# Scratch-arena size given a module-level constant, and the loop-local index in the source-degree one-hot step renamed

A Trainium2 kernel in raw Bass, reviewed for correctness before it was run.

## The reference

~~~python
import numpy as np
import jax
import jax.numpy as jnp
def _softmax(x, axis=-1):
    return jax.nn.softmax(x, axis=axis)
def _gelu(x):
    return jax.nn.gelu(x, approximate=True)
def _silu(x):
    return jax.nn.silu(x)
def _sigmoid(x):
    return jax.nn.sigmoid(x)
def _layernorm(x, axis=-1, eps=1e-05):
    m = jnp.mean(x, axis=axis, keepdims=True)
    v = jnp.var(x, axis=axis, keepdims=True)
    return (x - m) / jnp.sqrt(v + eps)
def _scatter_add(tgt, idx, src, axis=0):
    return tgt.at[idx].add(src)
def _segment_sum(src, seg, n):
    return jax.ops.segment_sum(src, seg, n)
kernel_name = 'mk_gnn_preln_d4_gnn_r16_358d30'
def setup_inputs(seed: int=0):
    np.random.seed(seed)
    _w = jnp.asarray
    def _rec_inputs():
        import jax
        import jax.numpy as jnp
        _gk = jax.random.key(seed)
        x = -0.0005121 + 1.001 * jax.random.normal(jax.random.fold_in(_gk, 1), (3125, 64), jnp.float32)
        src = jax.random.randint(jax.random.fold_in(_gk, 2), (100000,), 0, 3125, jnp.int32)
        dst = jax.random.randint(jax.random.fold_in(_gk, 3), (100000,), 0, 3125, jnp.int32)
        _o = jnp.argsort(dst, stable=True)
        src = src[_o]
        dst = dst[_o]
        edge_attr_64 = -8.16379e-05 + 0.999858 * jax.random.normal(jax.random.fold_in(_gk, 12), (100000, 64), jnp.float32)
        return (x, src, dst, edge_attr_64)
    x, src, dst, edge_attr_64 = _rec_inputs()
    def _L0_gnn_setup():
        import jax, jax.numpy as jnp
        import numpy as np
        N_NODES = 3125
        N_EDGES = 37500
        D = 64
        H = 4
        L = 4
        NEG_SLOPE = 0.2
        def _gat_layer(h, src_e, dst_e, W, al, ar, b):
            fs = (h @ W).reshape(N_NODES, H, D)
            el = jnp.einsum('nhd,hd->nh', fs, al)
            er = jnp.einsum('nhd,hd->nh', fs, ar)
            e = jax.nn.leaky_relu(el[src_e] + er[dst_e], NEG_SLOPE)
            m = jax.ops.segment_max(e, dst_e, num_segments=N_NODES)
            m = jax.lax.stop_gradient(m)
            ex = jnp.exp(e - m[dst_e])
            denom = jax.ops.segment_sum(ex, dst_e, num_segments=N_NODES)
            alpha = ex / denom[dst_e]
            msg = alpha[:, :, None] * fs[src_e]
            rst = jax.ops.segment_sum(msg, dst_e, num_segments=N_NODES)
            rst = rst + b.reshape(1, H, D)
            return rst.sum(axis=1)
        key = jax.random.key(seed)
        ks = jax.random.split(key, 9)
        feat = jax.random.normal(ks[0], (N_NODES, D), dtype=jnp.float32)
        src = jax.random.randint(ks[1], (N_EDGES,), 0, N_NODES, dtype=jnp.int32)
        dst = jax.random.randint(ks[2], (N_EDGES,), 0, N_NODES, dtype=jnp.int32)
        Ws = jax.random.normal(ks[3], (L, D, H * D), dtype=jnp.float32) / np.sqrt(D)
        attn_l = jax.random.normal(ks[4], (L, H, D), dtype=jnp.float32) / np.sqrt(D)
        attn_r = jax.random.normal(ks[5], (L, H, D), dtype=jnp.float32) / np.sqrt(D)
        gat_bias = jax.random.normal(ks[6], (L, H * D), dtype=jnp.float32) * 0.02
        h_bias = jax.random.normal(ks[7], (D,), dtype=jnp.float32) * 0.02
        return {'feat': feat, 'src': src, 'dst': dst, 'Ws': Ws, 'attn_l': attn_l, 'attn_r': attn_r, 'gat_bias': gat_bias, 'h_bias': h_bias}
    _L0_gnn_all = _L0_gnn_setup()
    _L0_gnn_in = {k: v for k, v in _L0_gnn_all.items() if k in ('Ws', 'attn_l', 'attn_r', 'gat_bias', 'h_bias')}
    del _L0_gnn_all
    def _L1_gnn_setup():
        import jax, jax.numpy as jnp
        import numpy as np
        N, D = (6250, 64)
        E, DE = (100000, 64)
        MSG_H, MSG_OUT = (128, 64)
        NODE_H = 128
        LN_EPS = 1e-05
        key = jax.random.key(seed)
        ks = jax.random.split(key, 10)
        def glorot(k, shape):
            fan_in = shape[0]
            return jax.random.normal(k, shape, jnp.float32) / jnp.sqrt(jnp.float32(fan_in))
        return {'nodes': jax.random.normal(ks[0], (N, D), jnp.float32), 'edges': jax.random.normal(ks[1], (E, DE), jnp.float32), 'senders': jax.random.randint(ks[2], (E,), 0, N, jnp.int32), 'receivers': jax.random.randint(ks[3], (E,), 0, N, jnp.int32), 'msg_W1': glorot(ks[4], (2 * D + DE, MSG_H)), 'msg_b1': jnp.zeros((MSG_H,), jnp.float32), 'msg_W2': glorot(ks[5], (MSG_H, MSG_OUT)), 'msg_b2': jnp.zeros((MSG_OUT,), jnp.float32), 'node_W1': glorot(ks[6], (D + MSG_OUT, NODE_H)), 'node_b1': jnp.zeros((NODE_H,), jnp.float32), 'node_W2': glorot(ks[7], (NODE_H, D)), 'node_b2': jnp.zeros((D,), jnp.float32), 'ln_scale': jnp.ones((D,), jnp.float32), 'ln_offset': jnp.zeros((D,), jnp.float32)}
    _L1_gnn_all = _L1_gnn_setup()
    _L1_gnn_in = {k: v for k, v in _L1_gnn_all.items() if k in ('msg_W1', 'msg_b1', 'msg_W2', 'msg_b2', 'node_W1', 'node_b1', 'node_W2', 'node_b2', 'ln_scale', 'ln_offset')}
    del _L1_gnn_all
    def _L2_gnn_setup():
        import jax, jax.numpy as jnp
        import numpy as np
        N_NODES = 6250
        N_EDGES = 75000
        H = 64
        L = 3
        BN_EPS = 1e-05
        key = jax.random.key(seed)
        ks = jax.random.split(key, 6)
        scale = 1.0 / np.sqrt(H)
        x = jax.random.normal(ks[0], (N_NODES, H), jnp.float32)
        edge_index = jax.random.randint(ks[1], (2, N_EDGES), 0, N_NODES)
        Wl = jax.random.normal(ks[2], (L, H, H), jnp.float32) * scale
        Wr = jax.random.normal(ks[3], (L, H, H), jnp.float32) * scale
        b = jnp.zeros((L, H), jnp.float32)
        gamma = jnp.ones((L, H), jnp.float32)
        beta = jnp.zeros((L, H), jnp.float32)
        Wp = jax.random.normal(ks[4], (H, L * H), jnp.float32) * (1.0 / np.sqrt(L * H))
        bp = jnp.zeros((H,), jnp.float32)
        return {'x': x, 'edge_index': edge_index, 'Wl': Wl, 'Wr': Wr, 'b': b, 'gamma': gamma, 'beta': beta, 'Wp': Wp, 'bp': bp}
    _L2_gnn_all = _L2_gnn_setup()
    _L2_gnn_in = {k: v for k, v in _L2_gnn_all.items() if k in ('Wl', 'Wr', 'b', 'gamma', 'beta', 'Wp', 'bp')}
    del _L2_gnn_all
    def _L3_gnn_setup():
        import jax, jax.numpy as jnp
        import numpy as np
        N_NODES = 6250
        N_EDGES = 100000
        D_IN = 64
        D_OUT = 64
        key = jax.random.key(seed)
        k1, k2, k3, k4 = jax.random.split(key, 4)
        x = jax.random.normal(k1, (N_NODES, D_IN), dtype=jnp.float32)
        W = jax.random.normal(k2, (D_OUT, D_IN), dtype=jnp.float32) * 0.1
        b = jax.random.normal(k3, (D_OUT,), dtype=jnp.float32) * 0.1
        edge_index = jax.random.randint(k4, (2, N_EDGES), 0, N_NODES, dtype=jnp.int64 if jax.config.jax_enable_x64 else jnp.int32)
        return {'x': x, 'W': W, 'b': b, 'edge_index': edge_index}
    _L3_gnn_all = _L3_gnn_setup()
    _L3_gnn_in = {k: v for k, v in _L3_gnn_all.items() if k in ('W', 'b')}
    del _L3_gnn_all
    return {'x': x, 'src': src, 'dst': dst, 'edge_attr_64': edge_attr_64, 'L0_gnn_Ws': _L0_gnn_in['Ws'], 'L0_gnn_attn_l': _L0_gnn_in['attn_l'], 'L0_gnn_attn_r': _L0_gnn_in['attn_r'], 'L0_gnn_gat_bias': _L0_gnn_in['gat_bias'], 'L0_gnn_h_bias': _L0_gnn_in['h_bias'], 'L1_gnn_msg_W1': _L1_gnn_in['msg_W1'], 'L1_gnn_msg_b1': _L1_gnn_in['msg_b1'], 'L1_gnn_msg_W2': _L1_gnn_in['msg_W2'], 'L1_gnn_msg_b2': _L1_gnn_in['msg_b2'], 'L1_gnn_node_W1': _L1_gnn_in['node_W1'], 'L1_gnn_node_b1': _L1_gnn_in['node_b1'], 'L1_gnn_node_W2': _L1_gnn_in['node_W2'], 'L1_gnn_node_b2': _L1_gnn_in['node_b2'], 'L1_gnn_ln_scale': _L1_gnn_in['ln_scale'], 'L1_gnn_ln_offset': _L1_gnn_in['ln_offset'], 'L2_gnn_Wl': _L2_gnn_in['Wl'], 'L2_gnn_Wr': _L2_gnn_in['Wr'], 'L2_gnn_b': _L2_gnn_in['b'], 'L2_gnn_gamma': _L2_gnn_in['gamma'], 'L2_gnn_beta': _L2_gnn_in['beta'], 'L2_gnn_Wp': _L2_gnn_in['Wp'], 'L2_gnn_bp': _L2_gnn_in['bp'], 'L3_gnn_W': _L3_gnn_in['W'], 'L3_gnn_b': _L3_gnn_in['b']}
def reference(x, src, dst, edge_attr_64, L0_gnn_Ws, L0_gnn_attn_l, L0_gnn_attn_r, L0_gnn_gat_bias, L0_gnn_h_bias, L1_gnn_msg_W1, L1_gnn_msg_b1, L1_gnn_msg_W2, L1_gnn_msg_b2, L1_gnn_node_W1, L1_gnn_node_b1, L1_gnn_node_W2, L1_gnn_node_b2, L1_gnn_ln_scale, L1_gnn_ln_offset, L2_gnn_Wl, L2_gnn_Wr, L2_gnn_b, L2_gnn_gamma, L2_gnn_beta, L2_gnn_Wp, L2_gnn_bp, L3_gnn_W, L3_gnn_b):
    import jax
    import jax.numpy as jnp
    def _L0_gnn_ref(feat, src, dst, Ws, attn_l, attn_r, gat_bias, h_bias):
        import jax, jax.numpy as jnp
        import numpy as np
        N_NODES = 3125
        N_EDGES = 37500
        D = 64
        H = 4
        L = 4
        NEG_SLOPE = 0.2
        def _gat_layer(h, src_e, dst_e, W, al, ar, b):
            fs = (h @ W).reshape(N_NODES, H, D)
            el = jnp.einsum('nhd,hd->nh', fs, al)
            er = jnp.einsum('nhd,hd->nh', fs, ar)
            e = jax.nn.leaky_relu(el[src_e] + er[dst_e], NEG_SLOPE)
            m = jax.ops.segment_max(e, dst_e, num_segments=N_NODES)
            m = jax.lax.stop_gradient(m)
            ex = jnp.exp(e - m[dst_e])
            denom = jax.ops.segment_sum(ex, dst_e, num_segments=N_NODES)
            alpha = ex / denom[dst_e]
            msg = alpha[:, :, None] * fs[src_e]
            rst = jax.ops.segment_sum(msg, dst_e, num_segments=N_NODES)
            rst = rst + b.reshape(1, H, D)
            return rst.sum(axis=1)
        loops = jnp.arange(N_NODES, dtype=src.dtype)
        src_e = jnp.concatenate([src, loops])
        dst_e = jnp.concatenate([dst, loops])
        h = feat
        for i in range(L):
            h = _gat_layer(h, src_e, dst_e, Ws[i], attn_l[i], attn_r[i], gat_bias[i])
        return h + h_bias
    def _L1_gnn_ref(nodes, edges, senders, receivers, msg_W1, msg_b1, msg_W2, msg_b2, node_W1, node_b1, node_W2, node_b2, ln_scale, ln_offset):
        import jax, jax.numpy as jnp
        import numpy as np
        N, D = (6250, 64)
        E, DE = (100000, 64)
        MSG_H, MSG_OUT = (128, 64)
        NODE_H = 128
        LN_EPS = 1e-05
        x = jnp.concatenate([nodes[senders], nodes[receivers], edges], axis=-1)
        h = jax.nn.relu(x @ msg_W1 + msg_b1)
        messages = jax.nn.relu(h @ msg_W2 + msg_b2)
        agg = jax.ops.segment_sum(messages, receivers, num_segments=nodes.shape[0])
        y = jnp.concatenate([nodes, agg], axis=-1)
        y = jax.nn.relu(y @ node_W1 + node_b1)
        y = y @ node_W2 + node_b2
        mean = jnp.mean(y, axis=-1, keepdims=True)
        var = jnp.var(y, axis=-1, keepdims=True)
        y = (y - mean) * jax.lax.rsqrt(var + LN_EPS) * ln_scale + ln_offset
        return nodes + y
    def _L2_gnn_ref(x, edge_index, Wl, Wr, b, gamma, beta, Wp, bp):
        import jax, jax.numpy as jnp
        import numpy as np
        N_NODES = 6250
        N_EDGES = 75000
        H = 64
        L = 3
        BN_EPS = 1e-05
        src, dst = (edge_index[0], edge_index[1])
        n = x.shape[0]
        deg = jax.ops.segment_sum(jnp.ones((src.shape[0],), x.dtype), dst, num_segments=n)
        inv_deg = (1.0 / jnp.maximum(deg, 1.0))[:, None]
        h = x
        layer_outputs = []
        for i in range(L):
            agg = jax.ops.segment_sum(h[src], dst, num_segments=n) * inv_deg
            h = agg @ Wl[i].T + b[i] + h @ Wr[i].T
            mu = h.mean(axis=0)
            var = h.var(axis=0)
            h = gamma[i] * (h - mu) * jax.lax.rsqrt(var + BN_EPS) + beta[i]
            h = jax.nn.relu(h)
            layer_outputs.append(h)
        h_cat = jnp.concatenate(layer_outputs, axis=-1)
        return h_cat @ Wp.T + bp
    def _L3_gnn_ref(x, W, b, edge_index):
        import jax, jax.numpy as jnp
        import numpy as np
        N_NODES = 6250
        N_EDGES = 100000
        D_IN = 64
        D_OUT = 64
        N = x.shape[0]
        loop = jnp.arange(N, dtype=edge_index.dtype)
        src = jnp.concatenate([edge_index[0], loop])
        dst = jnp.concatenate([edge_index[1], loop])
        E = src.shape[0]
        h = x @ W.T + b
        ones = jnp.ones((E,), dtype=h.dtype)
        deg = jax.ops.segment_sum(ones, src, num_segments=N)
        deg_inv_sqrt = jnp.where(deg > 0, jax.lax.rsqrt(jnp.maximum(deg, 1.0)), 0.0)
        norm = deg_inv_sqrt[src] * deg_inv_sqrt[dst]
        msg = norm[:, None] * h[src]
        agg_sum = jax.ops.segment_sum(msg, dst, num_segments=N)
        cnt = jax.ops.segment_sum(ones, dst, num_segments=N)
        out = agg_sum / jnp.maximum(cnt, 1.0)[:, None]
        return out
    edge_index = jnp.stack([src, dst])
    h = jnp.maximum(_layernorm(x, axis=-1), 0.0)
    x = x + _L0_gnn_ref(h, src, dst, L0_gnn_Ws, L0_gnn_attn_l, L0_gnn_attn_r, L0_gnn_gat_bias, L0_gnn_h_bias)
    h = jnp.maximum(_layernorm(x, axis=-1), 0.0)
    x = x + _L1_gnn_ref(h, edge_attr_64, src, dst, L1_gnn_msg_W1, L1_gnn_msg_b1, L1_gnn_msg_W2, L1_gnn_msg_b2, L1_gnn_node_W1, L1_gnn_node_b1, L1_gnn_node_W2, L1_gnn_node_b2, L1_gnn_ln_scale, L1_gnn_ln_offset)
    h = jnp.maximum(_layernorm(x, axis=-1), 0.0)
    x = x + _L2_gnn_ref(h, edge_index, L2_gnn_Wl, L2_gnn_Wr, L2_gnn_b, L2_gnn_gamma, L2_gnn_beta, L2_gnn_Wp, L2_gnn_bp)
    h = jnp.maximum(_layernorm(x, axis=-1), 0.0)
    x = x + _L3_gnn_ref(h, L3_gnn_W, L3_gnn_b, edge_index)
    return x
_drawn_inputs = setup_inputs
def setup_inputs(seed=0):
    import zlib
    import numpy as np
    out = dict(_drawn_inputs(seed))
    spreads = {'L1_gnn_msg_b1': (0.0, 0.275),
     'L1_gnn_msg_b2': (0.0, 0.1),
     'L1_gnn_node_b1': (0.0, 2.0),
     'L1_gnn_node_b2': (0.0, 0.8),
     'L1_gnn_ln_scale': (1.0, 0.2),
     'L1_gnn_ln_offset': (0.0, 0.46),
     'L2_gnn_b': (0.0, 2.0),
     'L2_gnn_gamma': (1.0, 0.534),
     'L2_gnn_beta': (0.0, 0.504),
     'L2_gnn_bp': (0.0, 0.449)}
    factors = {'L0_gnn_attn_r': 49.952, 'L0_gnn_h_bias': 8.0, 'L3_gnn_W': 8.0, 'L3_gnn_b': 64.0}
    for name, (base, spread) in spreads.items():
        noise = np.random.default_rng([zlib.crc32(name.encode()), seed]).standard_normal(out[name].shape)
        drawn = base * np.exp(spread * noise) if base else spread * noise
        out[name] = jnp.asarray(drawn.astype(out[name].dtype))
    for name, factor in factors.items():
        out[name] = (out[name] * factor).astype(out[name].dtype)
    return out
~~~

## The kernel before

This version passed the check below.

Parts that the change does not touch are left out, as marked.

~~~python
from contextlib import ExitStack
import numpy as np
import concourse.bass as bass
from concourse import mybir
from concourse.alu_op_type import AluOpType as ALU
f32 = mybir.dt.float32
bf16 = mybir.dt.bfloat16
f16 = mybir.dt.float16
i32 = mybir.dt.int32
ACT = mybir.ActivationFunctionType
AX = mybir.AxisListType
N, E, D = 3125, 100000, 64
P = 125
T = N // P
GT = 5
NG = T // GT
ROWLEN = P
NROW = E // ROWLEN
HALF = NROW // 2
BLK = 4
NBLK = E // BLK
CH = 8
BPC = CH // BLK
WC = 4
WE = WC * CH
HEADS = 4
L0, L2 = 4, 3
HID = 128
KEYCAP = 4095
KEYMUL = 4096
FAR = -1.0e30
MAXG = E // CH + (E // P) // CH + 3 * T + 2
RBITS = 14
RMUL = 1 << RBITS
assert MAXG <= RMUL
AW = HEADS * (D + 1)
ROW0 = D + 1 + HEADS + 1
WIN = 784
WT, WP = 7, 112
ASL = 2
BANK = 512
EXACT = 2048
RING = 5
PASSES = L2 + 1
def build(nc, x_in, src_in, dst_in, attr_in, W0, al0, ar0, gb0, hb0, mW1, mb1, mW2, mb2, nW1, nb1,
          nW2, nb2, lnS, lnO, Wl2, Wr2, b2_, gam2, bet2, Wp2, bp2, W3, b3, out):
    ctx = ExitStack()
    with ctx:
        def sb(name, shape, dt=f32):
            return ctx.enter_context(nc.sbuf_tensor(name, shape, dt))
        def pb(name, shape):
            return ctx.enter_context(nc.psum_tensor(name, shape, f32))
        def sem(name):
            return ctx.enter_context(nc.semaphore(name))
        def dram(name, shape, dt=f32):
            return nc.dram_tensor(name, shape, dt, kind="Internal").ap()
        starts_d = dram("starts_d", [N + 1], i32)
        keys_d = dram("keys_d", [N])
        meta_d = dram("meta_d", [N, 4], i32)
        srcs_d = dram("srcs_d", [E + WE], i32)
        runs_d = dram("runs_d", [NBLK, WE], i32)
        rec_d = dram("rec_d", [MAXG + WC, P, CH + BPC], i32)
        tab0_d = dram("tab0_d", [N + 1, ROW0])
        tab1_d = dram("tab1_d", [N + 1, D + 1])
        tab2_d = dram("tab2_d", [N + 1, D])
        hist_d = dram("hist_d", [64 * 64, 1])
        cnt_d = dram("cnt_d", [L0 * WIN, N], f16)
        invd_d = dram("invd_d", [N])
        ident = sb("ident", [128, 128])
        ones = sb("ones", [1, 128])
        tail_end = sb("tail_end", [1, 1], i32)
        nodeid = sb("nodeid", [P, T])
        nodeid_i = sb("nodeid_i", [P, T], i32)
        iota8 = sb("iota8", [P, CH])
        iota8_i = sb("iota8_i", [P, CH], i32)
        iota64 = sb("iota64", [P, 64], f16)
        iota64_i = sb("iota64_i", [P, 64], i32)
        step3 = sb("step3", [P, 3])
        iota_e = sb("iota_e", [P, WE])
        iota_ei = sb("iota_ei", [P, WE], i32)
        padrow = sb("padrow", [1, HID + 1 + HEADS + 1])
        ident16 = sb("ident16", [128, 128], f16)
        zeros16 = sb("zeros16", [P, BANK], f16)
        dense_i = sb("dense_i", [1, 1], i32)
        arena = sb("arena", [128, 26000])
        at = {"first": 0, "sums": 0}
        def share(part, parts, shape, dt=f32):
            words = int(np.prod(shape)) if dt in (f32, i32) else (int(np.prod(shape)) + 1) // 2
            lo = at[part]
            at[part] = lo + words
            assert at[part] <= 26000, (part, at[part])
            v = arena[0:parts, lo:lo + words]
            v = v if dt == f32 else v.bitcast(dt)[:, 0:int(np.prod(shape))]
            names = ["a", "b", "c"][:len(shape)]
            if len(shape) > 1:
                v = v.rearrange(f"p ({' '.join(names)}) -> p {' '.join(names)}", **dict(zip(names, shape)))
            return v
        firsts_i = share("first", 1, [NROW], i32)
        firsts = share("first", 1, [NROW])
        firsts_b = share("first", P, [NROW])
        wide_all = share("first", 128, [T * HID])
        wide = wide_all[0:P]
        kcount = sb("kcount", [P, T])
        krow = sb("krow", [P, T])
        krow_i = sb("krow_i", [P, T], i32)
        start_i = sb("start_i", [P, T], i32)
        end_i = sb("end_i", [P, T], i32)
        pf = [sb(f"pf{i}", [P, T]) for i in range(6)]
        pi = [sb(f"pi{i}", [P, T], i32) for i in range(4)]
        keys_b = sb("keys_b", [P, N])
        drows = keys_b[:, :].bitcast(i32).rearrange("p (t m) -> p t m", m=ROWLEN)
        rank_i = sb("rank_i", [P, T], i32)
        meta_o = sb("meta_o", [P, T, 4], i32)
        meta = sb("meta", [P, T, 4], i32)
        perm = sb("perm", [P, T], i32)
        nch_f = sb("nch_f", [P, T])
        tmax = sb("tmax", [P, T])
        cs_a = sb("cs_a", [1, T + 1])
        cs_b = sb("cs_b", [1, T + 1])
        cs_i = sb("cs_i", [1, T + 1], i32)
        edge_cur = sb("edge_cur", [P, T, 3])
        blk_ix = sb("blk_ix", [P, T], i32)
        blks = sb("blks", [P, T, WC * BPC])
        nrounds = sb("nrounds", [1, 2], i32)
        ranges = sb("ranges", [1, T], i32)
        deg = sb("deg", [P, T])
        dmax = sb("dmax", [P, 2])
        x = sb("x", [P, T, D])
        h = sb("h", [P, T, D])
        xc = sb("xc", [P, T, D])
        sq = sb("sq", [P, T, D])
        stat = sb("stat", [P, T])
        std = sb("std", [P, T])
        rstd = sb("rstd", [P, T])
        tab = sb("tab", [P, T, ROW0])
        er = sb("er", [P, T, HEADS])
        tr5 = sb("tr5", [128, GT, P])
        y = sb("y", [P, T, D])
        y_ = y[:, :, :].rearrange("p t d -> p (t d)")
        idx = sb("idx", [P, 2, CH + BPC], i32)
        rows = sb("rows", [P, 2, CH, ROW0])
        zz = sb("zz", [P, CH + 1, HEADS])
        pz = sb("pz", [P, CH + 1, HEADS])
        pe = sb("pe", [P, CH + 1, HEADS])
        mnew = sb("mnew", [P, HEADS])
        acc = sb("acc", [P, HEADS, D + 1])
        prod = share("first", P, [CH, HEADS, D + 1])
        rsave = sb("rsave", [P, HEADS])
        ids8 = sb("ids8", [P, CH])
        wofs = sb("wofs", [P, 1])
        iota_w_i = share("first", P, [WIN], i32)
        iota_w = share("first", P, [WIN], f16)
        onehot = share("first", P, [CH, WIN], f16)
        cb = share("first", P, [WIN], f16)
        ctT = share("first", WP, [WT, P], f16)
        spare = onehot.rearrange("p s w -> p (s w)")[:, 6 * L0 * 128:].bitcast(i32)
        recs = spare[:, 0:T * WC * (CH + BPC)].rearrange("p (t k c) -> p t k c", t=T, k=WC)
        raw_src = y_.bitcast(i32)[:, 0:T * WE].rearrange("p (t s) -> p t s", t=T)
        vmask = wide[:, 0:2 * T * WE].rearrange("p (k t s) -> p k t s", k=2, t=T)
        rden = sb("rden", [P, HEADS])
        u = sb("u", [P, HEADS, D])
        uT = sb("uT", [128, 2, P])
        cat = share("first", P, [T, 2 * D])
        BnT = wide_all[:, 0:N].rearrange("p (t n) -> p t n", n=P)
        attr = share("first", P, [2, CH, D])
        at_s = share("first", P, [CH, 2 * D])
        atT = share("first", 128, [2, CH // 2, P])
        hidB = share("first", 128, [2, CH // 2, P])
        real = sb("real", [P, CH])
        hidT = share("first", 128, [2, CH // 2, P])
        msgs = share("first", P, [2, CH // 2, D])
        msum = sb("msum", [P, D])
        macc = sb("macc", [P, D])
        zT5 = share("first", 128, [GT, P])
        srcs_i = share("first", P, [NROW], i32)
        hilo_i = share("first", P, [2, NROW], i32)
        hilo = sb("hilo", [P, 2, NROW], f16)
        OHC = NROW // T
        oh = onehot[:, :, :].rearrange("p s w -> p (s w)")[:, 0:2 * OHC * 64]\
            .rearrange("p (k c n) -> p k c n", k=2, c=OHC)
        hist = sb("hist", [64, 64])
        hTall = share("sums", D, [T, P])
        aggT = share("sums", 128, [N])
        invd_b = share("sums", 128, [N])
        hp12 = share("sums", P, [T, 2 * D], bf16)
        hp3 = share("sums", P, [T, 2 * D], bf16)
        cring = share("sums", P, [RING, N], f16)
        yT = keys_b[0:D, :].rearrange("p (t n) -> p t n", n=P)
        bnst = sb("bnst", [D, 8])
        wst = sb("wst", [128, 2, D])
        iw = sb("iw", [D, 2 * D])
        agg = sb("agg", [P, T, D])
        odeg = sb("odeg", [P, T])
        dinv = sb("dinv", [P, T])
        invd = sb("invd", [P, T])
        W1b = sb("W1b", [D, HID])
        W1ca = sb("W1ca", [2 * D, HID])
        W2s = sb("W2s", [HID, D])
        b1c = sb("b1c", [HID, 1])
        b2b = sb("b2b", [P, D])
        nW1s = sb("nW1s", [128, HID])
        nW2s = sb("nW2s", [HID, D])
        nb1c = sb("nb1c", [HID, 1])
        nb2b = sb("nb2b", [P, D])
        lnSb = sb("lnSb", [P, D])
        lnOb = sb("lnOb", [P, D])
        wnat = sb("wnat", [D, 10, D])
        wT = sb("wT", [D, 10, D])
        bnc = sb("bnc", [D, 3, L2])
        bpb = sb("bpb", [P, D])
        b3b = sb("b3b", [P, D])
# ... lines 212 to 215 left out
        WL = sb("WL", [D, L0 + 1, 2 * HEADS])
# ... lines 217 to 321 left out
        s_oh = sem("one_hots_made")
        s_hist = sem("counts_made")
        s_histo = sem("counts_summed")
        s_histst = sem("counts_stored")
# ... lines 326 to 356 left out
        MAXC = MAXG - 1
# ... lines 358 to 361 left out
        def chunk_range(eng, t):
            both = eng.value_load(ranges[0:1, bass.ds(t, 1)], min_val=0, max_val=MAXC * RMUL + MAXC)
            return eng.snap(both // RMUL), eng.snap(both % RMUL)
        def chunk_count(eng):
            return eng.value_load(cs_i[0:1, T:T + 1], min_val=T + 1, max_val=MAXC)
        def round_count(eng):
            return eng.value_load(nrounds[0:1, 0:1], min_val=1, max_val=MAXC // WC + 1)
        def store_records(eng, rounds, odd):
            with eng.Fori(0, rounds) as r:
                wait_reg(eng, s_recm, r + 1)
                with eng.Fori(0, (T + 1 - odd) // 2) as t2:
                    t = t2 * 2 + odd
                    lo, hi = chunk_range(eng, t)
                    first = eng.snap(lo + r * WC)
                    left = eng.snap(hi - first)
                    at = eng.snap(first % MAXG)
                    rec = recs[:, bass.ds(t, 1), :, :].rearrange("p o k c -> p (o k) c")
                    for n in range(WC + 1):
                        with eng.If(left >= n if n == WC else (left <= 0 if n == 0 else left == n)):
                            if n == 0:
                                eng.sem_inc(s_recst, 16)
                            else:
                                eng.dma_start(rec_d[bass.ds(at, n)].rearrange("k p c -> p k c"), rec[:, 0:n, :])\
                                   .then_inc(s_recst, 16)
        block = ctx.enter_context(nc.Block())
        @block.sync
        def _(eng):
            with nc.allow_non_contiguous_dma("the receivers of every 125th edge, and node records"):
# ... lines 390 to 444 left out
                def load_index(c, b):
                    eng.dma_start(idx[:, b, :], rec_d[bass.ds(c, 1)].rearrange("o p c -> (o p) c"))\
                       .then_inc(s_idx[b], 16)
                def relay_pass(k, landed, per_chunk):
                    wait_reg(eng, s_clear, k + 1)
                    with eng.Fori(0, pairs) as n:
                        following = eng.snap((n + 1) % pairs)
                        for b in range(2):
                            eng.wait_ge(landed[b], (n + 1) * 16 * per_chunk).then_inc(s_rows, 1)
# ... lines 454 to 592 left out
        def _(eng):
# ... lines 594 to 621 left out
            def exp_chunk(layer, t, c):
# ... lines 623 to 626 left out
                for s in range(CH - ASL, CH):
                    for hh in range(HEADS):
                        last = eng.activation(prod[:, s, hh, :],
                                              rows[:, bass.ds(c % 2, 1), s, 0:D + 1].rearrange("p o c -> p (o c)"),
                                              ACT.Copy, scale=pe[:, s, hh:hh + 1])
                last.then_inc(s_proda, 1)
            def tile_rest(layer, t):
                done = layer * T + t + 1
                eng.wait_ge(s_hn, done)
                eng.activation(tab[:, bass.ds(t, 1), 0:D].rearrange("p o d -> p (o d)"), hn_ps[:, 0:D], ACT.Copy)
                eng.activation(tab[:, bass.ds(t, 1), D + 1:D + 1 + HEADS].rearrange("p o d -> p (o d)"),
                               hn_ps[:, D:D + HEADS], ACT.Copy)
                eng.activation(er[:, bass.ds(t, 1), :].rearrange("p o d -> p (o d)"),
                               hn_ps[:, D + HEADS:D + 2 * HEADS], ACT.Copy)
                eng.drain().then_inc(s_tabr, 1)
# ... lines 642 to 644 left out
                eng.wait_ge(s_ctT, done)
                eng.dma_start(cnt_d[bass.ds(layer * WIN, WIN), bass.ds(t * P, P)].rearrange("(k p) i -> p k i", p=WP),
                              ctT).then_inc(s_cntst, 16)
            eng.wait_ge(s_cs, 1)
            chunks = chunk_count(eng)
            with eng.Fori(0, L0) as layer:
                with eng.Fori(0, T) as t:
# ... lines 652 to 654 left out
                    with eng.If(t > 0):
                        tile_rest(layer, eng.snap((t + (T - 1)) % T))
                    with eng.Fori(lo + 1, hi) as c:
                        exp_chunk(layer, t, c)
# ... lines 659 to 674 left out
            def stage_features(c):
                eng.wait_ge(s_rows, chunks * L0 + c + 1)
                eng.activation(at_s[:, :, 0:D], attr[:, bass.ds(c % 2, 1), :, :].rearrange("p o s d -> p (o s) d"),
                               ACT.Copy)
                eng.activation(at_s[:, :, D:2 * D], rows[:, bass.ds(c % 2, 1), :, 0:D].rearrange("p o s d -> p (o s) d"),
                               ACT.Copy).then_inc(s_at, 1)
                for q in range(2):
# ... lines 682 to 725 left out
        def _(eng):
# ... lines 727 to 774 left out
            def tile_rest(layer, t):
                done = layer * T + t + 1
                wait_reg(eng, s_uT, done)
                wl = W0s[:, bass.ds(layer, 1), :, :].rearrange("p o k d -> p (o k) d")
                eng.matmul(hn_ps, uT[:, 0, :], wl[:, 0, :], start=True, stop=False)
                eng.matmul(hn_ps, uT[:, 1, :], wl[:, 1, :], start=False, stop=False)
                eng.matmul(hn_ps, ident[0:P, 0:P], gbs[:, bass.ds(layer, 1), :].rearrange("p o d -> p (o d)"),
                           start=False, stop=True).then_inc(s_hn, 1)
                wait_reg(eng, s_cb, done + 1)
# ... lines 784 to 786 left out
            with eng.Fori(0, L0) as layer:
                with eng.Fori(0, T) as t:
                    done = layer * T + t + 1
                    lo, hi = chunk_range(eng, t)
                    wait_reg(eng, s_own, done)
                    own = tab[:, bass.ds(t, 1), 0:D + 1].to_broadcast([P, HEADS, D + 1])
                    eng.matmul(acc_ps, ident[0:P, 0:P], own, start=True, stop=True).then_inc(s_accp, 1)
                    wait_reg(eng, s_cb, done)
# ... lines 795 to 797 left out
                    with eng.If(t > 0):
                        tile_rest(layer, eng.snap((t + (T - 1)) % T))
                    with eng.Fori(lo, hi) as c:
                        sum_chunk(layer * chunks + c)
# ... lines 802 to 848 left out
            with eng.Fori(0, chunks) as c:
# ... lines 850 to 852 left out
                with eng.If(c < T):
                    wait_reg(eng, s_oh, c + 1)
                    for k in range(OHC):
                        last = eng.matmul(hist_ps, oh[:, 0, k, :], oh[:, 1, k, :], start=False, stop=False,
                                          skip_group_check=True)
                    last.then_inc(s_hist, 1)
            eng.wait_ge(s_oh, T)
            eng.matmul(hist_ps, zeros16[:, 0:64], zeros16[:, 0:64], start=False, stop=True, skip_group_check=True)\
               .then_inc(s_hist, 1)
            eng.wait_ge(s_tab1, 3)
            for g in range(NG):
# ... lines 864 to 883 left out
            def sums(k):
                with eng.If(dense == 1):
# ... lines 886 to 890 left out
                    with eng.Fori(0, T // RING) as r:
                        for b in range(RING):
                            wait_reg(eng, s_ring[b], (k * (T // RING) + r + 1) * 16)
                            for part in (hp12, hp3):
                                lhs = part[:, bass.ds(r * RING + b, 1), :].rearrange("p o c -> p (o c)")
                                for g in range(0, N, BANK):
                                    w = min(BANK, N - g)
# ... lines 898 to 935 left out
        def _(eng):
            V = nc.vector
# ... lines 938 to 1089 left out
                V.tensor_tensor(vmask[:, 0], vmask[:, 0], vmask[:, 1], ALU.mult)
                V.drain()
                wait_reg(eng, s_raw, (r + 1) * 16 * T)
                V.scalar_tensor_tensor(vmask[:, 1], raw_src, float(-N), vmask[:, 0], ALU.add, ALU.mult)
                V.drain()
                with eng.If(r > 0):
                    wait_reg(eng, s_recst, r * 16 * T)
                V.tensor_scalar(recs[:, :, :, 0:CH], vmask[:, 1].rearrange("p t (k s) -> p t k s", k=WC), float(N), None, ALU.add)
                V.tensor_scalar(recs[:, :, :, CH:CH + BPC], blks[:, :, :].rearrange("p t (k s) -> p t k s", k=WC),
                                float(NBLK - 1), None, ALU.min)
                V.tensor_tensor(edge_cur[:, :, :], edge_cur[:, :, :], step3[:, :].unsqueeze(1).to_broadcast([P, T, 3]), ALU.add)
                V.drain().then_inc(s_recm, 1)
                V.tensor_scalar(blk_ix[:, :], edge_cur[:, :, 0], float(NBLK - 1), None, ALU.min)
                V.drain().then_inc(s_bix, 1)
            V.sem_inc(s_free, 2)
            V.sem_inc(s_cntu, 1)
            V.sem_inc(s_cb, 1)
            V.sem_inc(s_cntst, 16)
            with eng.Fori(0, L0) as layer:
                wait_reg(eng, s_tabr, (layer + 1) * T)
                with eng.Fori(0, T) as t:
                    lo, hi = chunk_range(eng, t)
                    own = tab[:, bass.ds(t, 1), :].rearrange("p o c -> p (o c)")
                    er_t = er[:, bass.ds(t, 1), :].rearrange("p o c -> p (o c)")
                    V.drain()
                    V.tensor_tensor(mnew[:, :], own[:, D + 1:D + 1 + HEADS], er_t, ALU.add)
                    V.memset(acc[:, :, :], 0.0)
                    V.memset(rsave[:, :], 0.0)
                    V.drain().then_inc(s_own, 1)
                    V.scalar_tensor_tensor(zz[:, CH, :], mnew[:, :], 0.2, mnew[:, :], ALU.mult, ALU.max)
                    V.drain()
                    with eng.Fori(lo, hi) as c:
                        eng.wait_ge(s_rows, layer * chunks + c + 1)
                        R = rows[:, bass.ds(c % 2, 1), :, :].rearrange("p o s c -> p (o s) c")
                        V.tensor_tensor(zz[:, 0:CH, :], R[:, :, D + 1:D + 1 + HEADS],
                                        er_t.unsqueeze(1).to_broadcast([P, CH, HEADS]), ALU.add)
                        V.drain()
                        V.tensor_tensor(acc[:, :, :], acc[:, :, :],
                                        rsave[:, :].unsqueeze(2).to_broadcast([P, HEADS, D + 1]), ALU.mult)
                        V.tensor_scalar(ids8[:, :], R[:, :, ROW0 - 1], wofs[:, 0:1], None, ALU.add)
                        V.scalar_tensor_tensor(zz[:, 0:CH, :], zz[:, 0:CH, :], 0.2, zz[:, 0:CH, :], ALU.mult, ALU.max)
                        V.drain()
                        V.tensor_reduce(mnew[:, :], zz[:, :, :].rearrange("p s h -> p h s"), AX.X, ALU.max)
                        V.drain()
                        V.tensor_tensor(pz[:, :, :], zz[:, :, :], mnew[:, :].unsqueeze(1).to_broadcast([P, CH + 1, HEADS]),
                                        ALU.subtract).then_inc(s_z, 1)
                        eng.wait_ge(s_accp, c + (layer * chunks + layer * T + t + 1))
                        V.tensor_tensor(acc[:, :, :], acc[:, :, :], acc_ps, ALU.add)
                        eng.wait_ge(s_p, layer * chunks + c + 1)
                        V.tensor_copy(rsave[:, :], pe[:, CH, :])
                        V.tensor_copy(zz[:, CH, :], mnew[:, :])
                        V.tensor_tensor(prod[:, 0:CH - ASL],
                                        R[:, 0:CH - ASL, 0:D + 1].unsqueeze(2).to_broadcast([P, CH - ASL, HEADS, D + 1]),
                                        pe[:, 0:CH - ASL, :].unsqueeze(3).to_broadcast([P, CH - ASL, HEADS, D + 1]), ALU.mult)\
                         .then_inc(s_prod, 1)
                        eng.wait_ge(s_cntu, c + (layer * chunks + 1))
                        for k in range(CH):
                            if k == 2:
                                eng.wait_ge(s_proda, layer * chunks + c + 1)
                            last = V.tensor_scalar(onehot[:, k, :], iota_w, ids8[:, k:k + 1], None, ALU.is_equal)
                            if k == 2:
                                last.then_inc(s_free, 1)
                        last.then_inc(s_ones, 1)
                    V.drain()
                    V.tensor_tensor(acc[:, :, :], acc[:, :, :],
                                    rsave[:, :].unsqueeze(2).to_broadcast([P, HEADS, D + 1]), ALU.mult)
                    V.drain()
                    eng.wait_ge(s_accp, hi + (layer * chunks + layer * T + t + 1))
                    V.tensor_tensor(acc[:, :, :], acc[:, :, :], acc_ps, ALU.add)
                    V.drain()
                    V.reciprocal(rden[:, :], acc[:, :, D])
                    V.drain()
                    V.tensor_tensor(u[:, :, :], acc[:, :, 0:D], rden[:, :].unsqueeze(2).to_broadcast([P, HEADS, D]),
                                    ALU.mult).then_inc(s_u, 1)
                V.tensor_scalar(wofs[:, :], wofs[:, :], float(-WIN), None, ALU.add)
                V.drain()
            eng.wait_ge(s_tabr, (L0 + 1) * T)
            V.tensor_tensor(x[:, :, :], x[:, :, :], tab[:, :, 0:D], ALU.add)
            V.drain()
            V.tensor_tensor(x[:, :, :], x[:, :, :], hbb[:, :].unsqueeze(1).to_broadcast([P, T, D]), ALU.add)
            V.drain()
            normed(2, x, h, True)
            V.tensor_copy(cat[:, :, 0:D], h[:, :, :])
            V.tensor_copy(tab[:, :, 0:D], h[:, :, :])
            V.memset(tab[:, :, D:D + 1], 1.0)
            V.drain().then_inc(s_h, 1)
            eng.wait_ge(s_w1, 16 * 12)
            eng.wait_ge(s_srcc, 16)
            V.tensor_scalar(hilo_i[:, 0, :], srcs_i[:, :], 6, None, ALU.logical_shift_right)
            V.tensor_scalar(hilo_i[:, 1, :], srcs_i[:, :], 63, None, ALU.bitwise_and)
            eng.wait_ge(s_mms, NG)
            V.drain().then_inc(s_tab1, 1)
            V.sem_inc(s_hist, 1)
            V.tensor_copy(hilo[:, :, :], hilo_i[:, :, :])
            V.drain()
            with eng.Fori(0, T) as t:
                lo, hi = chunk_range(eng, t)
                V.memset(macc[:, :], 0.0)
                BT = BnT[:, bass.ds(t, 1), :].to_broadcast([128, CH // 2, P])
                with eng.Fori(lo, hi) as c:
                    wait_reg(eng, s_rows, chunks * L0 + c + 1)
                    V.tensor_copy(real[:, :], rows[:, bass.ds(c % 2, 1), :, D].rearrange("p o s -> p (o s)"))
                    V.drain()
                    eng.wait_ge(s_at, c + 1).then_inc(s_free, 1)
                    for q in range(2):
                        eng.wait_ge(s_hidp, c * 2 + q + 1)
                        V.tensor_tensor(hidB[:, q, :, :], hid_ps[q], BT, ALU.add).then_inc(s_pre, 1)
                    for q in range(2):
                        eng.wait_ge(s_msg, c * 2 + q + 1)
                        V.tensor_tensor(msgs[:, q, :, :], msg_ps[q], b2b[:, :].unsqueeze(1).to_broadcast([P, CH // 2, D]),
                                        ALU.add)
                        V.drain()
                        V.scalar_tensor_tensor(msgs[:, q, :, :], msgs[:, q, :, :], 0.0,
                                               real[:, q * (CH // 2):(q + 1) * (CH // 2)].unsqueeze(2).to_broadcast([P, CH // 2, D]), ALU.max, ALU.mult)
                    V.drain()
                    V.tensor_reduce(msum[:, :], msgs[:, :, :, :].rearrange("p q k d -> p d (q k)"), AX.X, ALU.add)
                    V.drain()
                    V.tensor_tensor(macc[:, :], macc[:, :], msum[:, :], ALU.add)
                    V.drain()
                    with eng.If(c < T):
                        share_ = eng.snap(c % T)
                        eng.wait_ge(s_hist, share_ + 1)
                        hl = hilo[:, :, bass.ds(share_ * OHC, OHC)]
                        for k in range(2):
                            V.tensor_tensor(oh[:, k, :, :], iota64[:, :].unsqueeze(1).to_broadcast([P, OHC, 64]),
                                            hl[:, k, :].unsqueeze(2).to_broadcast([P, OHC, 64]), ALU.is_equal)
                        V.drain().then_inc(s_oh, 1)
                V.tensor_copy(cat[:, bass.ds(t, 1), D:2 * D].rearrange("p o d -> p (o d)"), macc[:, :])
                V.drain()
            eng.wait_ge(s_hist, T + 2)
            V.tensor_copy(hist[:, :], hist_ps)
            V.drain().then_inc(s_histo, 1)
            V.sem_inc(s_tab1, 1)
            for g in range(NG):
                j = slice(g * GT, (g + 1) * GT)
                eng.wait_ge(s_mm2, g + 1)
                V.tensor_tensor(y[:, j, :], mm2_ps[:, :, 0:D], nb2b[:, :].unsqueeze(1).to_broadcast([P, GT, D]), ALU.add)\
                 .then_inc(s_mm2s, 1)
            V.drain()
            normed(3, y, y, False)
            V.tensor_tensor(y[:, :, :], y[:, :, :], lnSb[:, :].unsqueeze(1).to_broadcast([P, T, D]), ALU.mult)
            V.tensor_tensor(x[:, :, :], x[:, :, :], h[:, :, :], ALU.add)
            V.drain()
            V.tensor_tensor(y[:, :, :], y[:, :, :], lnOb[:, :].unsqueeze(1).to_broadcast([P, T, D]), ALU.add)
            V.drain()
            V.tensor_tensor(x[:, :, :], x[:, :, :], y[:, :, :], ALU.add)
            V.drain()
            eng.wait_ge(s_cntst, 16 * (L0 * T + 1))
            normed(4, x, h, True)
            V.tensor_copy(tab[:, :, 0:D], h[:, :, :])
            V.tensor_scalar(stat[:, :], deg[:, :], 1.0, None, ALU.max)
            V.drain().then_inc(s_h, 1)
            V.sem_inc(s_tab2, 1)
            V.reciprocal(invd[:, :], stat[:, :]).then_inc(s_invd, 1)
            V.tensor_copy(iw[:, 0:D], ident[0:D, 0:D])
            V.memset(hp3, 0.0)
            V.tensor_tensor(x[:, :, :], x[:, :, :], bpb[:, :].unsqueeze(1).to_broadcast([P, T, D]), ALU.add)
            V.drain()
            def sum_pass(k):
                with eng.Fori(0, T) as t:
                    lo, hi = chunk_range(eng, t)
                    V.memset(macc[:, :], 0.0)
                    with eng.Fori(lo, hi) as c:
                        eng.wait_ge(s_rows, chunks * k + c + 1)
                        R = rows[:, bass.ds(c % 2, 1), :, :].rearrange("p o s c -> p (o s) c")
                        V.tensor_reduce(msum[:, :], R[:, :, 0:D].rearrange("p s d -> p d s"), AX.X, ALU.add)\
                         .then_inc(s_free, 1)
                        V.drain()
                        V.tensor_tensor(macc[:, :], macc[:, :], msum[:, :], ALU.add)
                        V.drain()
                    V.tensor_copy(agg[:, bass.ds(t, 1), :].rearrange("p o d -> p (o d)"), macc[:, :])
                    V.drain()
            dense = is_dense(eng)
            V.sem_inc(s_ringf, RING)
            def sums(k, scaled):
                with eng.If(dense == 1):
                    V.tensor_copy(hp12[:, :, 0:D], tab[:, :, 0:D])
                    V.drain()
                    V.tensor_tensor(xc[:, :, :], tab[:, :, 0:D], hp12[:, :, 0:D], ALU.subtract)
                    V.drain()
                    V.tensor_copy(hp12[:, :, D:2 * D], xc[:, :, :])
                    V.drain()
                    V.tensor_tensor(hp3[:, :, D:2 * D], xc[:, :, :], hp12[:, :, D:2 * D], ALU.subtract)
                    V.drain().then_inc(s_parts, 1)
                    eng.wait_ge(s_aggp, k + 1)
                    if scaled:
                        V.tensor_tensor(aggT, allT_ps, invd_b, ALU.mult).then_inc(s_aggT, 1)
                    else:
                        V.tensor_copy(aggT, allT_ps).then_inc(s_aggT, 1)
                with eng.If(dense == 0):
                    V.memset(aggT[D:2 * D, :], 0.0)
                    sum_pass(k + (L0 + 1))
                    if scaled:
                        V.tensor_tensor(agg[:, :, :], agg[:, :, :], invd[:, :].unsqueeze(2).to_broadcast([P, T, D]),
                                        ALU.mult)
                    V.drain().then_inc(s_parts, 1)
            eng.wait_ge(s_invb, 16)
            with eng.Fori(0, L2) as layer:
                for k in range(2):
                    V.tensor_copy(wst[k * D:(k + 1) * D, 0, :], wT[:, bass.ds(layer, 1), :].rearrange("p o d -> p (o d)"))
                V.tensor_copy(wst[0:D, 1, :], wT[:, bass.ds(layer + 3, 1), :].rearrange("p o d -> p (o d)"))
                V.tensor_copy(iw[:, D:2 * D], wT[:, bass.ds(layer + 6, 1), :].rearrange("p o d -> p (o d)"))
                V.tensor_copy(bnst[:, 4:5], bnc[:, 0, bass.ds(layer, 1)])
                V.drain()
                sums(layer, True)
                eng.wait_ge(s_yc, layer + 1)
                V.tensor_reduce(bnst[:, 0:1], yT[:, :, :].rearrange("p t n -> p (t n)"), AX.X, ALU.add)
                V.drain()
                V.tensor_scalar(bnst[:, 0:1], bnst[:, 0:1], 1.0 / N, None, ALU.mult)
                V.drain()
                V.tensor_scalar(yT[:, :, :], yT[:, :, :], bnst[:, 0:1], None, ALU.subtract)
                V.drain()
                V.tensor_tensor_reduce(out=aggT[0:D, :], in0=yT[:, :, :].rearrange("p t n -> p (t n)"),
                                       in1=yT[:, :, :].rearrange("p t n -> p (t n)"), scale=1.0, scalar=0.0,
                                       op0=ALU.mult, op1=ALU.add, accum_out=bnst[:, 3:4])
                V.drain()
                V.tensor_scalar(bnst[:, 1:2], bnst[:, 3:4], 1.0 / N, 1e-5, ALU.mult, ALU.add).then_inc(s_bn, 1)
                eng.wait_ge(s_bns, layer + 1)
                V.reciprocal(bnst[:, 7:8], bnst[:, 2:3])
                V.drain()
                V.tensor_tensor(bnst[:, 5:6], bnst[:, 7:8], bnc[:, 1, bass.ds(layer, 1)], ALU.mult)
                V.tensor_copy(bnst[:, 6:7], bnc[:, 2, bass.ds(layer, 1)])
                V.drain().then_inc(s_scale, 1)
                eng.wait_ge(s_backc, layer + 1)
                V.tensor_tensor(x[:, :, :], x[:, :, :], tiles_ps[0:P, :, D:2 * D], ALU.add).then_inc(s_xd, 1)
                V.drain()
                with eng.If(layer < L2 - 1):
                    V.sem_inc(s_tab2, 1)
            normed(5, x, h, True)
            for k in range(2):
                V.tensor_copy(wst[k * D:(k + 1) * D, 0, :], ident[0:D, 0:D])
            V.drain().then_inc(s_h, 1)
            eng.wait_ge(s_y, L2 + 1)
            V.tensor_tensor(y[:, :, :], tiles64_ps, b3b[:, :].unsqueeze(1).to_broadcast([P, T, D]), ALU.add)\
             .then_inc(s_xd, 1)
            eng.wait_ge(s_deg, 16 * T)
            V.tensor_scalar(stat[:, :], odeg[:, :], 1.0, None, ALU.add).then_inc(s_var, 1)
            eng.wait_ge(s_std, 6)
            V.reciprocal(dinv[:, :], std[:, :])
            V.drain()
            V.tensor_tensor(tab[:, :, 0:D], y[:, :, :], dinv[:, :].unsqueeze(2).to_broadcast([P, T, D]), ALU.mult)
            V.tensor_scalar(stat[:, :], deg[:, :], 1.0, None, ALU.add)
            V.drain().then_inc(s_tab2, 1)
# ... lines 1333 to 1343 left out
_INS = ['x', 'src', 'dst', 'edge_attr_64', 'L0_gnn_Ws', 'L0_gnn_attn_l', 'L0_gnn_attn_r', 'L0_gnn_gat_bias',
# ... lines 1345 to 1347 left out
def kernel(**inputs):
# ... lines 1349 to 1352 left out
    for name in _INS:
        a = np.ascontiguousarray(inputs[name])
        arrays[f"in_{name}_dram"] = a
        args.append(nc.dram_tensor(f"in_{name}_dram", a.shape, mybir.dt.from_np(a.dtype), kind="ExternalInput").ap())
    args.append(nc.dram_tensor("out_0_dram", [N, D], f32, kind="ExternalOutput").ap())
# ... lines 1358 to 1361 left out
~~~

## The change

The change names the size of the shared scratch buffer. `ARENA = 26000` now sizes the `arena` tensor and bounds the bump allocator `share`, so that the two cannot drift apart. In the Vector engine's message-passing loop, the register that selects which part of the source list is turned into one-hot rows is renamed from `share_` to `part_of_list`, because the old name nearly matched the allocator's. The instruction streams and the memory layout are meant to stay as they were.

~~~diff
--- before.py
+++ after.py
@@ -37,8 +37,9 @@
 ROW0 = D + 1 + HEADS + 1
 WIN = 784
 WT, WP = 7, 112
 ASL = 2
+ARENA = 26000
 BANK = 512
 EXACT = 2048
 RING = 5
 PASSES = L2 + 1
@@ -81,15 +82,15 @@
         padrow = sb("padrow", [1, HID + 1 + HEADS + 1])
         ident16 = sb("ident16", [128, 128], f16)
         zeros16 = sb("zeros16", [P, BANK], f16)
         dense_i = sb("dense_i", [1, 1], i32)
-        arena = sb("arena", [128, 26000])
+        arena = sb("arena", [128, ARENA])
         at = {"first": 0, "sums": 0}
         def share(part, parts, shape, dt=f32):
             words = int(np.prod(shape)) if dt in (f32, i32) else (int(np.prod(shape)) + 1) // 2
             lo = at[part]
             at[part] = lo + words
-            assert at[part] <= 26000, (part, at[part])
+            assert at[part] <= ARENA, (part, at[part])
             v = arena[0:parts, lo:lo + words]
             v = v if dt == f32 else v.bitcast(dt)[:, 0:int(np.prod(shape))]
             names = ["a", "b", "c"][:len(shape)]
             if len(shape) > 1:
@@ -1206,11 +1207,11 @@
                     V.drain()
                     V.tensor_tensor(macc[:, :], macc[:, :], msum[:, :], ALU.add)
                     V.drain()
                     with eng.If(c < T):
-                        share_ = eng.snap(c % T)
-                        eng.wait_ge(s_hist, share_ + 1)
-                        hl = hilo[:, :, bass.ds(share_ * OHC, OHC)]
+                        part_of_list = eng.snap(c % T)
+                        eng.wait_ge(s_hist, part_of_list + 1)
+                        hl = hilo[:, :, bass.ds(part_of_list * OHC, OHC)]
                         for k in range(2):
                             V.tensor_tensor(oh[:, k, :, :], iota64[:, :].unsqueeze(1).to_broadcast([P, OHC, 64]),
                                             hl[:, k, :].unsqueeze(2).to_broadcast([P, OHC, 64]), ALU.is_equal)
                         V.drain().then_inc(s_oh, 1)
~~~

## The check

The check is the build for the chip, then a run in the instruction-level simulator with its race detector on. The run must end, and the outputs must be finite and agree with the reference within bounds. The ways it can end:

A. it passes
B. a data race: two accesses to the same memory (SBUF, PSUM or DRAM) that nothing orders, a PSUM bank conflict among them
C. a semaphore race: a wait that different increments can meet, or an increment or clear that is not ordered with a wait and can change what the wait sees
D. deadlock or hang: instructions wait on each other for ever, whether the build finds the cycle, the simulator stops, or the run times out
E. NaN or inf turns up in an output or on the way
F. wrong values: finite, but they differ from the reference by more than the check allows
G. a read of memory that was never written or still holds another tile's data, or an access out of bounds
H. the build refuses the kernel: no space, an operand or instruction that the hardware rules do not allow, or a check of the builder such as low-precision accumulation
I. the chip stops the program with an error

## The review, before the run

**Arena size.** `ARENA` is a module global defined before `build` runs. It replaces the literal in `sb("arena", [128, ARENA])` and in `assert at[part] <= ARENA`, with the same value. The `share` calls, their order and their shapes do not change, so every offset is the same.

The "first" part was summed over the visible calls:
- `firsts_i`, `firsts` and `firsts_b` take 2400 words, and `wide_all` takes 25·128 = 3200, giving 5600.
- `prod` brings it to 7680, `iota_w_i` to 8464, `iota_w` to 8856, `onehot` to 11992, `cb` to 12384 and `ctT` to 12822.
- `cat` brings it to 16022, `attr` and `at_s` to 18070, and `atT`, `hidB` and `hidT` to 21070.
- `msgs` brings it to 21582, `zT5` to 22207, `srcs_i` to 23007 and `hilo_i` to 24607.

The "sums" part reaches 20388 with `cring`. Any `share` calls in the left-out lines met the same bound before the change. The arena takes 104000 bytes per partition, as before.

**Renamed register.** `part_of_list = eng.snap(c % T)` feeds `eng.wait_ge(s_hist, part_of_list + 1)` and `bass.ds(part_of_list * OHC, OHC)`. Both visible uses of the old name inside the `If` were renamed. The expressions, the engine and the place of the `snap` are the same, so the register operations should be the same.

**Slice bounds.** `OHC = NROW // T` is 800 // 25 = 32. The largest start is 24·32 = 768 and the slice ends at 800, the length of `hilo`'s last axis. `oh` takes 2·32·64 = 4096 of the 6272 f16 elements of `onehot`.

**`s_hist` and `s_oh`.** `V.sem_inc(s_hist, 1)` gives the first credit. At c = 0 the wait is for 1 and is met. At c = k the wait is for k + 1, that is, k completions of the TensorE group ending `last.then_inc(s_hist, 1)`. So `oh` is rewritten only after its last reader finished.

TensorE waits `s_oh` at `c + 1`, and Vector raises it once per trip with c < T. `chunk_count` has a minimum of T + 1, so all 25 trips occur. The closing zero matmul adds one more, so `s_hist` ends at 1 + 25 + 1 = 27, matching `eng.wait_ge(s_hist, T + 2)`.

**Other buffers in the loop.** The `rows` release at `s_at`, and `hidB`, `msgs`, `macc` and the PSUM tensors, keep their instructions and waits. `s_free` still has one increment per chunk here. `spare`, which overlays `onehot` from f16 element 3072, is used for `recs` in the earlier phase, and its offset is unchanged.

**Numerics, dtypes and uninitialised reads.** No operand, dtype, constant or order of evaluation changes. The one-hot comparison still compares small integers in f16, from 0 to 63, which are exact.

**Name scope.** `part_of_list` does not collide with `share`'s parameter `part` or TensorE's loop variable `part`. The place deserving the least trust is a use of `share_` in the left-out Vector lines, which would then be an undefined name at build. The old name was assigned only inside this late loop, the tail left out after it is about ten lines, and a reader elsewhere would lie outside the `If` that gives the index its meaning. The diff adds exactly one line in total, which agrees with the hunk positions, so nothing else moved.

The earlier version passed, and this one should build the same program.

Chances: A 97%, B 0.5%, C 0.3%, D 0.4%, E 0.2%, F 0.4%, G 0.2%, H 0.9%, I 0.1%.

Forecast: A

## The result

The version passed the check.

## Which parts matter

Each of these was run through the same check:

- the change without its part at lines 85 to 85 (from `arena = sb("arena", [128, 26000])`) of the kernel before: passed the check
- the change without its part at lines 1210 to 1212 (from `share_ = eng.snap(c % T)`) of the kernel before: passed the check

## Why

The change alters names, not values. `ARENA = 26000` is a module global, read in `sb("arena", [128, ARENA])` and in `assert at[part] <= ARENA, (part, at[part])`. Both places held the literal 26000 before. `share` takes its offsets from `at[part]` and the shapes, and neither changed, so every view starts where it did.

The bound also has room. The visible calls bring the "first" part to 24607 words and the "sums" part to 20388. A constant below 24607 would have stopped the build at the assertion. A tensor smaller than the asserted bound could have let a view be asked for past the end of `arena`. Using one name in both places excludes that second slip.

The second part renames a local. `part_of_list = eng.snap(c % T)` has two readers, `eng.wait_ge(s_hist, part_of_list + 1)` and `bass.ds(part_of_list * OHC, OHC)`, and both were renamed. The `snap` stays on the same engine, inside the same `with eng.If(c < T):`, with the same expression. If one reader had kept `share_`, the name would have been undefined and Python would have stopped the build. That slip was not run.

The protocol around the renamed register is the place that could have suffered from a wrong value. Vector writes `oh` and raises `s_oh` with `V.drain().then_inc(s_oh, 1)`. TensorE waits `wait_reg(eng, s_oh, c + 1)`, reads `oh` in its matmuls and raises `s_hist` on the last one.

`V.sem_inc(s_hist, 1)` gives one credit ahead of the loop. In the trip c = 0 Vector therefore passes its wait for 1. In the trip c = k it needs k TensorE completions, so it cannot overwrite `oh` before the previous group has read it.

The totals close as well. There are 25 shares (T = 25), and the one credit, 25 groups and the closing zero matmul make 27. That meets `eng.wait_ge(s_hist, T + 2)`. All 25 shares need at least 25 chunks. A chunk record has P·CH = 1000 edge slots, so 100000 edges need at least 100 chunks.

Had the wait used `part_of_list` without the `+ 1`, it would have asked for one completion fewer, and this wait would no longer have kept Vector from rewriting `oh` while TensorE was still reading it. Whether the `s_msg` wait earlier in the same trip would also have ordered the two depends on TensorE lines left out here. Had it asked for one more, the first trip would have waited for a completion that needs that same trip's `s_oh`. Neither was run.

The slice bounds are unchanged: OHC is 800 // 25 = 32, the last start is 24·32 = 768, and the slice ends at 800, the length of the last axis of `hilo`. The `oh` view needs 2·32·64 = 4096 of the 6272 f16 elements of `onehot`.

The runs agree with this. The version passed, the change without its line-85 part passed, and the change without the rename passed. Either of these two parts can be left out without effect on the check; the assertion's use of `ARENA` was not left out by itself.

The evidence does not include a comparison of the generated programs. That the instruction streams are identical is read from the source. The left-out lines could hold another use of either name; the passing runs show only that none of them breaks the build or the result.

## On a chip

The pass says nothing new about the chip: as read from the code, the change leaves the instructions and addresses alone, and no chip run is shown. The Trainium skill's page "PSUM — Partial Sum Buffer" says that accumulation bits persist from earlier kernels, so the `start=False` matmuls into `hist_ps` rest on how that bank was first prepared, in lines left out here.

## The review in hindsight

The forecast of a pass was right. The deciding step was to check that both readers of the old name were renamed and that the expression stayed the same: "The expressions, the engine and the place of the `snap` are the same". Together with the allocator argument, that "every offset is the same", it left nothing for the machine to do differently. The counts of `s_hist` were also worked out and close at 27.

One step leaned on a declaration. "`chunk_count` has a minimum of T + 1, so all 25 trips occur" takes `min_val` of a register load as proof. The stronger argument is in the shapes: 1000 edge slots per record against 100000 edges gives at least 100 chunks. The conclusion does not change.

The residual doubt, a use of `share_` in left-out lines, was rightly named as the place deserving the least trust. The passing build shows that it caused no failure.

## What to carry to other kernels

For a rename, list every reader of the old name, check that the new name is not already in use in that scope, and check that the expression, the engine and the enclosing block of its assignment stay the same. For a literal turned into a constant, check that every place that must agree now uses the constant, and add up the allocations against it. The surrounding semaphore counts are then expected to come out as before, but recount them once around the renamed value, because an index that also sets a wait threshold carries both the address and the ordering.
